# A change to a kernel

A Trainium2 kernel in Tile for eight cores. Each change is traced through the code before it is run; then its result is given, and at the end why.

## The inputs

From the reference program:

~~~python
kernel_name = 'mk_seq_preln_d1_jaxref_r8_515cb0'
~~~

The reference program's inputs, by name, type and shape, before any split over the cores:

~~~text
L0_attn_x: bfloat16 [8, 512, 256]
L0_attn_Wq: bfloat16 [256, 256]
L0_attn_bq: bfloat16 [256]
L0_attn_Wk: bfloat16 [64, 256]
L0_attn_bk: bfloat16 [64]
L0_attn_Wv: bfloat16 [64, 256]
L0_attn_bv: bfloat16 [64]
L0_attn_Wo: bfloat16 [256, 256]
L0_attn_bo: bfloat16 [256]
L0_ffn_gate_w: bfloat16 [64, 256]
L0_ffn_gu_w: bfloat16 [64, 128, 256]
L0_ffn_dp_w: bfloat16 [64, 256, 64]
L0_ffn_sh_gate_w: bfloat16 [64, 256]
L0_ffn_sh_up_w: bfloat16 [64, 256]
L0_ffn_sh_down_w: bfloat16 [256, 64]
L0_ffn_sh_gate1_w: bfloat16 [1, 256]
~~~

## The kernel

This version passes the check below.

~~~python
import contextlib
import numpy as np
import ml_dtypes
from concourse import mybir
import concourse.bass as bass
from concourse.libnrt import (
    PhysicalAddress,
    get_dma_mask_from_physical,
    logical_to_physical_core_id,
)
BF = mybir.dt.bfloat16
F32 = mybir.dt.float32
ACT = mybir.ActivationFunctionType
ALU = mybir.AluOpType
AX = mybir.AxisListType
ALL = ("core_a", "core_b", "hbm")
GROUPS = [list(range(8))]
T = 512
NEG = -1e30
HEADROOM = 75.0
L_MIN = 1e-29
def input_shard_spec():
    return {
        "L0_attn_x": (ALL, None, None),
        "L0_ffn_gu_w": (ALL, None, None),
        "L0_ffn_dp_w": (ALL, None, None),
    }
def _consts():
    ident = np.eye(128, dtype=np.float32)
    r = np.arange(128)
    perm = ((r[:, None] // 32 == r[None, :] // 32) & (r[:, None] % 16 == r[None, :] % 16)).astype(np.float32)
    src = np.concatenate([np.arange(16), np.arange(8, 16), np.arange(0, 8)])
    selq = np.zeros((128, 4, 2, 32), np.float32)
    selk = np.zeros((128, 4, 32), np.float32)
    for a in range(32):
        for j in range(4):
            selk[16 * j + src[a], j, a] = 1.0
            for g in range(4):
                if j < 2:
                    selq[64 * j + 16 * g + src[a], g, j, a] = 1.0
    fold = perm * (r[None, :] % 32 < 16)
    aug = (r[:, None] % 32 - 16 == np.arange(4)[None, :]).astype(np.float32)
    kone = -aug.sum(1, keepdims=True)
    first = (r[:, None] // 32 == r[None, :] // 32) & (r[:, None] % 32 < 16)
    seln = np.stack([first * aug[None, :, g] for g in range(4)], 1)
    mask_t = np.where(r[None, :] > r[:, None], NEG, 0.0)
    mats = np.concatenate([ident, selq.reshape(128, 256), selk.reshape(128, 128), aug, kone], 1)
    mats2 = np.concatenate([perm, fold, mask_t, mask_t.T, seln.reshape(128, 512), seln.sum(1) * 1.046875], 1)
    d = np.arange(8, dtype=np.float32)
    theta = (10000.0 ** (-2.0 * d / 16.0)).astype(np.float32)
    ang = np.arange(1, T + 1, dtype=np.float32)[None, :] * theta[:, None]
    cos = np.cos(ang)
    sin = np.sin(ang)
    cs = np.tile(np.concatenate([cos, cos, -sin, sin], 0), (4, 1))
    b = ml_dtypes.bfloat16
    return mats.astype(b), mats2.astype(b), cs.astype(b)
def kernel(tc, ins, outs):
    nc = tc.nc
    out = outs[0]
    mats_np, mats2_np, cs_np = _consts()
    mats_d = nc.inline_tensor(mats_np, name="kmats")
    mats2_d = nc.inline_tensor(mats2_np, name="kmats2")
    cs_d = nc.inline_tensor(cs_np, name="kcs")
    with contextlib.ExitStack() as es:
        pool = es.enter_context(tc.tile_pool(name="sb", bufs=1))
        work = es.enter_context(tc.tile_pool(name="wk", bufs=3))
        psum = es.enter_context(tc.tile_pool(name="ps", bufs=1, space=bass.MemoryType.PSUM))
        dram = es.enter_context(tc.tile_pool(name="dr", bufs=1, space=bass.MemoryType.DRAM))
        ET = mybir.EngineType
        def ps_tile(tag, shape, dt=F32):
            return psum.tile(shape, dt, tag=tag, name=tag, bufs={"gu": 3, "S": 3, "av": 1, "acc": 1}[tag])
        x = pool.tile([128, 4, 256], BF, name="x")
        xs = ins["L0_attn_x"].rearrange("o (c p) h -> p (o c) h", p=128)
        mats = pool.tile([128, 517], BF, name="mats")
        mats2 = pool.tile([128, 1152], BF, name="mats2")
        wq_n = pool.tile([128, 2, 256], BF, name="wq_n")
        wkv_n = pool.tile([64, 2, 256], BF, name="wkv_n")
        b_n = pool.tile([128, 3], BF, name="b_n")
        cs = pool.tile([128, T], BF, name="cs")
        gu_n = pool.tile([128, 8, 256], BF, name="gu_n")
        dp_n = pool.tile([128, 2, 8, 64], BF, name="dp_n")
        wo_n = pool.tile([128, 2, 256], BF, name="wo_n")
        gt_n = pool.tile([65, 256], BF, name="gt_n")
        sh_n = pool.tile([128, 256], BF, name="sh_n")
        sd_n = pool.tile([128, 2, 64], BF, name="sd_n")
        bvb = pool.tile([128, 64], BF, name="bvb")
        bob = pool.tile([128, 256], BF, name="bob")
        gus = ins["L0_ffn_gu_w"].rearrange("e i h -> i e h")
        nc.sync.dma_start(out=x[:], in_=xs)
        nc.scalar.dma_start(out=mats[:], in_=mats_d[:, :])
        nc.sync.dma_start(out=wq_n[:], in_=ins["L0_attn_Wq"].rearrange("(c p) h -> p c h", p=128))
        nc.scalar.dma_start(out=wkv_n[:, 0], in_=ins["L0_attn_Wk"][:, :])
        nc.scalar.dma_start(out=wkv_n[:, 1], in_=ins["L0_attn_Wv"][:, :])
        nc.sync.dma_start(out=gu_n[:, 0:4], in_=gus[:, 0:4])
        nc.scalar.dma_start(out=cs[:], in_=cs_d[:, :])
        nc.scalar.dma_start(out=mats2[:], in_=mats2_d[:, :])
        nc.sync.dma_start(out=gu_n[:, 4:8], in_=gus[:, 4:8])
        for ht in range(2):
            nc.sync.dma_start(
                out=dp_n[:, ht], in_=ins["L0_ffn_dp_w"][:, 128 * ht : 128 * ht + 128].rearrange("e p i -> p e i")
            )
        nc.gpsimd.dma_start(out=b_n[:, 0:2], in_=ins["L0_attn_bq"].rearrange("(c p) -> p c", p=128))
        nc.gpsimd.dma_start(out=b_n[0:64, 2:3], in_=ins["L0_attn_bk"][:].unsqueeze(1))
        nc.gpsimd.dma_start(out=bvb[:], in_=ins["L0_attn_bv"][:].partition_broadcast(128))
        nc.sync.dma_start(out=wo_n[:], in_=ins["L0_attn_Wo"].rearrange("(c p) h -> p c h", p=128))
        nc.sync.dma_start(out=bob[:], in_=ins["L0_attn_bo"][:].partition_broadcast(128))
        nc.sync.dma_start(out=gt_n[0:64], in_=ins["L0_ffn_gate_w"][:, :])
        nc.sync.dma_start(out=gt_n[64:65], in_=ins["L0_ffn_sh_gate1_w"][:, :])
        nc.sync.dma_start(out=sh_n[0:64], in_=ins["L0_ffn_sh_gate_w"][:, :])
        nc.sync.dma_start(out=sh_n[64:128], in_=ins["L0_ffn_sh_up_w"][:, :])
        nc.sync.dma_start(out=sd_n[:], in_=ins["L0_ffn_sh_down_w"].rearrange("(two p) i -> p two i", two=2))
        land = pool.tile([128, 8, 4, 256], BF, name="land")
        landf = land[:].rearrange("p a b c -> p (a b c)").bitcast(F32)
        nc.vector.memset(landf[:, 0:2400], 0.0)
        nc.gpsimd.memset(landf[:, 2400:4096], 0.0)
        mhalf = pool.tile([128, 1], F32, name="mhalf")
        nc.gpsimd.memset(mhalf[:], -0.5)
        va = pool.tile([128, 4, 4, 17], BF, name="va")
        nc.gpsimd.memset(va[:, :, :, 16:17], 1.0)
        ident = mats[:, 0:128]
        selq = mats[:, 128:384]
        selk = mats[0:64, 384:512]
        perm = mats2[:, 0:128]
        fold = mats2[:, 128:256]
        late_q = mats2[:, 256:384]
        late_k = mats2[:, 384:512]
        seln = mats2[:, 512:1024]
        selkn = mats2[:, 1024:1152]
        augc = pool.tile([128, 5], F32, name="augc")
        kone = augc[:, 4:5]
        mps = [pool.tile([128, 532], BF, name=f"mp{i}") for i in range(2)]
        for t in mps:
            nc.gpsimd.memset(t[:], 0.0)
        def transpose(dst_ps, src, k):
            nc.tensor.transpose(dst_ps, src, ident[0:k, 0:k])
        wg_m = [pool.tile([128, 1024], BF, name=f"wg_m{i}") for i in range(2)]
        wd_m = pool.tile([128, 1024], BF, name="wd_m")
        wg = [pool.tile([128, 8, 1024], BF, name=f"wg{i}") for i in range(2)]
        wd = pool.tile([128, 8, 1024], BF, name="wd")
        cc = es.enter_context(
            tc.collective(replica_groups=GROUPS, shared_outs=[wg[0][:], wg[1][:], wd[:], land[:]], sems=7)
        )
        def bcast(k, dst, src):
            inc = cc.remote_dma_broadcast_einops(dst[:], src[:], remote_sem=cc.sems[k], repeat="R p f -> S p R f")
            cc.wait_inc(cc.sems[k], inc, acquire=[dst[:]])
        def prep_gu(half):
            ps = ps_tile("gu", [128, 2, 2, 2, 2, 64], BF)
            for prl in range(2):
                for kt in range(2):
                    for e2 in range(2):
                        transpose(ps[:, prl, kt, :, e2, :], gu_n[:, 4 * half + 2 * prl + e2, kt * 128 : kt * 128 + 128], 128)
            pf = ps[:].rearrange("p a b c d e -> p (a b c d e)")
            nc.scalar.copy(wg_m[half][:, 0:512], pf[:, 0:512])
            nc.vector.tensor_copy(wg_m[half][:, 512:1024], pf[:, 512:1024])
            bcast(half, wg[half], wg_m[half])
        def prep_dp():
            ps = ps_tile("gu", [128, 4, 2, 128], BF)
            for pr in range(4):
                for tw in range(2):
                    transpose(ps[:, pr, tw], dp_n[:, tw, 2 * pr : 2 * pr + 2].rearrange("p a b -> p (a b)"), 128)
            pf = ps[:].rearrange("p a b c -> p (a b c)")
            nc.scalar.copy(wd_m[:, 0:512], pf[:, 0:512])
            nc.vector.tensor_copy(wd_m[:, 512:1024], pf[:, 512:1024])
            bcast(2, wd, wd_m)
        xb = pool.tile([128, 4, 256], F32, name="xb")
        xhT = pool.tile([128, 2, T], BF, name="xhT")
        xh1 = pool.tile([128, 4, 256], BF, name="xh1")
        mv1 = pool.tile([128, 4, 2], F32, name="mv1")
        rs1 = pool.tile([128, 4], F32, name="rs1")
        def ln1_stats(i0, i1):
            for i in range(i0, i1):
                st = work.tile([128, 6], F32, name="st")
                nc.vector.bn_stats(st[:], x[:, i])
                nc.vector.bn_aggr(mv1[:, i], st[:])
            n = i1 - i0
            ve = work.tile([128, 4], F32, name="ve1", bufs=2)
            nc.vector.tensor_scalar(ve[:, 0:n], mv1[:, i0:i1, 1], 1e-5, None, ALU.add)
            nc.gpsimd.tensor_tensor(rs1[:, i0:i1], ve[:, 0:n], mhalf[:].to_broadcast([128, n]), ALU.pow)
        def ln1(i):
            nc.vector.tensor_scalar(xh1[:, i], x[:, i], mv1[:, i, 0:1], rs1[:, i : i + 1], ALU.subtract, ALU.mult)
            ps = ps_tile("S", [128, 2, 128], BF)
            for kt in range(2):
                transpose(ps[:, kt], xh1[:, i, kt * 128 : (kt + 1) * 128], 128)
            nc.scalar.copy(xhT[:, :, i * 128 : (i + 1) * 128], ps[:])
        wqT = pool.tile([128, 2, 4, 128], BF, name="wqT")
        wkvT = pool.tile([128, 2, 192], BF, name="wkvT")
        bqk = pool.tile([128, 5], F32, name="bqk")
        def prep_qkv():
            nc.scalar.copy(augc[:], mats[:, 512:517])
            for kt in range(2):
                ps = ps_tile("S", [128, 4, 2, 64])
                for ot in range(2):
                    nc.tensor.matmul(
                        ps[:, :, ot], wq_n[:, ot, kt * 128 : kt * 128 + 128], selq, start=True, stop=True,
                        skip_group_check=True,
                    )
                wf = wqT[:, kt].rearrange("p a b -> p (a b)")
                pf = ps[:].rearrange("p a b c -> p (a b c)")
                if kt == 0:
                    nc.scalar.copy(wf, pf)
                else:
                    nc.vector.tensor_copy(wf, pf)
            ps = ps_tile("av", [128, 2, 192])
            for kt in range(2):
                sl = slice(kt * 128, kt * 128 + 128)
                nc.tensor.matmul(ps[:, kt, 0:128], wkv_n[:, 0, sl], selk, start=True, stop=True, skip_group_check=True)
                nc.tensor.matmul(
                    ps[:, kt, 128:192], wkv_n[:, 1, sl], ident[0:64, 0:64], start=True, stop=True, skip_group_check=True
                )
            nc.scalar.copy(wkvT[:], ps[:])
            ps = ps_tile("acc", [128, 5])
            for g in range(4):
                for ot in range(2):
                    nc.tensor.matmul(
                        ps[64 * ot : 64 * ot + 64, g : g + 1], selq[:, 64 * g : 64 * g + 64], b_n[:, ot : ot + 1],
                        start=True, stop=True, skip_group_check=True,
                    )
            nc.tensor.matmul(ps[:, 4:5], selk, b_n[0:64, 2:3], start=True, stop=True, skip_group_check=True)
            nc.vector.tensor_copy(bqk[:], ps[:])
        qT = pool.tile([128, 4, T], BF, name="qT")
        kT = pool.tile([128, T], BF, name="kT")
        kaug = pool.tile([128, T], BF, name="kaug")
        k32 = pool.tile([128, T], BF, name="k32")
        ksq = pool.tile([128, T], BF, name="ksq")
        qaug = pool.tile([128, 4, T], BF, name="qaug")
        def k_copies(t0, t1):
            sl = slice(t0, t1)
            ps = ps_tile("S", [128, t1 - t0])
            nc.tensor.matmul(ps[:], perm, k32[:, sl], start=True, stop=True)
            nc.scalar.copy(kT[:, sl], ps[:])
        def qkv(t0, t1, norms):
            n = t1 - t0
            sl = slice(t0, t1)
            ps = ps_tile("S", [128, n])
            for kt in range(2):
                nc.tensor.matmul(ps[:], wkvT[:, kt, 0:128], xhT[:, kt, sl], start=kt == 0, stop=kt == 1)
            nc.vector.scalar_tensor_tensor(k32[:, sl], ps[:], bqk[:, 4:5], cs[:, sl], ALU.add, ALU.mult)
            nc.scalar.activation(ksq[:, sl], ps[:], ACT.Square, bias=bqk[:, 4:5])
            yield
            sq = work.tile([128, 4, 384], BF, name="sq", bufs=1) if norms else None
            for g in range(4):
                pq = ps_tile("gu", [128, n])
                for kt in range(2):
                    nc.tensor.matmul(pq[:], wqT[:, kt, g], xhT[:, kt, sl], start=kt == 0, stop=kt == 1)
                nc.vector.scalar_tensor_tensor(qT[:, g, sl], pq[:], bqk[:, g : g + 1], cs[:, sl], ALU.add, ALU.mult)
                if norms:
                    nc.scalar.activation(sq[:, g, 0:n], pq[:], ACT.Square, bias=bqk[:, g : g + 1])
                if g == 0:
                    if not norms:
                        k_copies(t0, t1)
                    ps = ps_tile("S", [128, n])
                    nc.tensor.matmul(ps[:], fold, k32[:, sl], start=True, stop=True)
                    nc.scalar.activation(kaug[:, sl], ps[:], ACT.Identity, bias=kone)
                yield
            for i in range(t0 // 128, t1 // 128):
                pv = ps_tile("S", [128, 64])
                for kt in range(2):
                    nc.tensor.matmul(
                        pv[:], xhT[:, kt, i * 128 : (i + 1) * 128], wkvT[:, kt, 128:192], start=kt == 0, stop=kt == 1
                    )
                nc.vector.tensor_tensor(
                    va[:, i, :, 0:16],
                    pv[:].rearrange("p (j d) -> p j d", j=4),
                    bvb[:].rearrange("p (j d) -> p j d", j=4),
                    ALU.add,
                )
            yield
            if not norms:
                return
            nk = ps_tile("S", [128, 4, 128])
            nc.tensor.matmul(nk[:].rearrange("p a b -> p (a b)"), selkn, ksq[:], start=True, stop=True)
            km = work.tile([128, 4], F32, name="km", bufs=1)
            nc.vector.tensor_reduce(km[:], nk[:], AX.X, ALU.max)
            for i in range(1, 4):
                nc.vector.tensor_tensor(km[:, i : i + 1], km[:, i : i + 1], km[:, i - 1 : i], ALU.max)
            nq = ps_tile("S", [128, 3, 128])
            for g in range(4):
                nc.tensor.matmul(
                    nq[:].rearrange("p a b -> p (a b)"), seln[:, 128 * g : 128 * g + 128], sq[:, g], start=g == 0,
                    stop=g == 3,
                )
            b2 = work.tile([128, 3, 128], F32, name="b2", bufs=1)
            nc.vector.tensor_tensor(b2[:], nq[:], km[:, 1:4].unsqueeze(2).to_broadcast([128, 3, 128]), ALU.mult)
            c = [(s_ / 2 - 4 * HEADROOM, 0.5 / s_) for s_ in (400.0, 800.0, 1600.0)]
            u1 = work.tile([128, 3, 128], F32, name="u1", bufs=1)
            u2 = work.tile([128, 3, 128], F32, name="u2", bufs=1)
            nc.vector.tensor_scalar(u1[:], b2[:], c[0][1], c[0][0] - c[1][0], ALU.mult, ALU.add)
            nc.vector.scalar_tensor_tensor(u2[:], b2[:], c[1][1], u1[:], ALU.mult, ALU.min)
            yield
            nc.vector.tensor_scalar(u1[:], u2[:], c[1][0] - c[2][0], None, ALU.add)
            nc.vector.scalar_tensor_tensor(u2[:], b2[:], c[2][1], u1[:], ALU.mult, ALU.min)
            sh = work.tile([128, 3, 128], BF, name="sh", bufs=1)
            nc.vector.tensor_scalar(sh[:], u2[:], c[2][0], 0.0, ALU.add, ALU.max)
            yield
            for g in range(4):
                pf = ps_tile("S", [128, n])
                nc.tensor.matmul(pf[:], fold, qT[:, g, sl], start=True, stop=True)
                nc.vector.scalar_tensor_tensor(
                    qaug[:, g, sl], sh[:].rearrange("p a b -> p (a b)"), augc[:, g : g + 1], pf[:], ALU.mult, ALU.add
                )
                yield
        wsm = pool.tile([128, 2, 450], BF, name="wsm")
        sdT = pool.tile([64, 256], BF, name="sdT")
        def prep_small():
            ps = ps_tile("acc", [128, 2, 450], BF)
            for kt in range(2):
                sl = slice(kt * 128, (kt + 1) * 128)
                for ot in range(2):
                    transpose(ps[:, kt, ot * 128 : (ot + 1) * 128], wo_n[:, ot, sl], 128)
                transpose(ps[:, kt, 256:384], sh_n[:, sl], 128)
                transpose(ps[:, kt, 384:449], gt_n[:, sl], 65)
            nc.scalar.copy(wsm[:, :, 0:449], ps[:, :, 0:449])
            ps = ps_tile("S", [64, 2, 128], BF)
            for tw in range(2):
                transpose(ps[:, tw], sd_n[:, tw], 128)
            nc.vector.tensor_copy(sdT[:], ps[:].rearrange("p a b -> p (a b)"))
        woT = wsm[:, :, 0:256]
        shT = wsm[:, :, 256:384]
        gtT = wsm[:, :, 384:449]
        def true_max(i):
            q_sl = slice(i * 128, (i + 1) * 128)
            L = (i + 1) * 128
            nh = (4, 2, 1, 1)[i]
            mx = work.tile([128, 16], F32, name="mx", bufs=2)
            order = [(g, j) for g in range(0, 4, nh) for j in range(4)]
            for b0 in range(0, len(order), 3):
                batch = [(g, j, ps_tile("S", [128, nh, L])) for g, j in order[b0 : b0 + 3]]
                for h in range(nh):
                    for g, j, S in batch:
                        rows = slice(32 * j, 32 * j + 32)
                        nc.tensor.matmul(
                            S[:, h], qT[rows, g + h, q_sl], kT[rows, 0:L], start=h == 0, stop=False,
                            skip_group_check=True,
                        )
                for g, j, S in batch:
                    nc.tensor.matmul(
                        S[:, :, i * 128 : L], late_k, ident.unsqueeze(1).to_broadcast([128, nh, 128]),
                        start=False, stop=True, skip_group_check=True,
                    )
                    nc.vector.tensor_reduce(mx[:, 4 * j + g : 4 * j + g + nh], S[:], AX.X, ALU.max)
                yield
            mp = mps[i % 2]
            nc.vector.tensor_scalar(
                mp[:, 16:532].rearrange("p (g r) -> p g r", r=129)[:, :, 0:128:32],
                mx[:].rearrange("p (j g) -> p g j", g=4), 1.0, None, ALU.mult,
            )
            pm = ps_tile("S", [128, 4, 128])
            nc.tensor.matmul(pm[:], fold, qT[:, :, q_sl], start=True, stop=False, skip_group_check=True)
            for g in range(4):
                nc.tensor.matmul(
                    pm[:, g], mp[:, g * 128 : (g + 1) * 128], ident, start=False, stop=g == 3, skip_group_check=True
                )
            nc.scalar.copy(qaug[:, :, q_sl], pm[:])
            yield
        yall = pool.tile([128, 4, 16, 16], BF, name="yall")
        lall = pool.tile([128, 4, 16], F32, name="lall")
        def attention(i):
            q_sl = slice(i * 128, (i + 1) * 128)
            av = ps_tile("av", [128, 16, 17])
            def weigh(kt, j, P):
                for g in range(4):
                    nc.tensor.matmul(
                        av[:, 4 * j + g], P[:, g], va[:, kt, j],
                        start=(kt == i and j == 0 and g == 0), stop=(kt == 0), skip_group_check=True,
                    )
            prev = []
            units = [(kt, j) for kt in range(i, -1, -1) for j in range(4)]
            for b0 in range(0, len(units), 3):
                batch = [(kt, j, ps_tile("S", [128, 4, 128])) for kt, j in units[b0 : b0 + 3]]
                PT = work.tile([128, 3, 4, 128], BF, name="PT", bufs=4)
                for kt, j, S in batch:
                    rows = slice(32 * j, 32 * j + 32)
                    nc.tensor.matmul(
                        S[:], kaug[rows, kt * 128 : (kt + 1) * 128], qaug[rows, :, q_sl], start=True, stop=kt != i,
                        skip_group_check=True,
                    )
                for u, (kt, j, S) in enumerate(batch):
                    if kt == i:
                        nc.tensor.matmul(
                            S[:], late_q, ident.unsqueeze(1).to_broadcast([128, 4, 128]),
                            start=False, stop=True, skip_group_check=True,
                        )
                    nc.scalar.activation(PT[:, u], S[:], ACT.Exp, scale=0.25)
                for p in prev:
                    weigh(*p)
                prev = [(kt, j, PT[:, u]) for u, (kt, j, S) in enumerate(batch)]
                yield
            for p in prev:
                weigh(*p)
            nc.vector.tensor_scalar(lall[:, i], av[:, :, 16], 1e-30, None, ALU.max)
            rl = work.tile([128, 16], F32, name="rl")
            nc.vector.reciprocal(rl[:], lall[:, i])
            nc.vector.tensor_tensor(
                yall[:, i], av[:, :, 0:16], rl[:].unsqueeze(2).to_broadcast([128, 16, 16]), ALU.mult
            )
            yield
        x1 = pool.tile([128, 4, 256], F32, name="x1")
        x2T = pool.tile([128, 2, T], BF, name="x2T")
        wTd = dram.tile([4, 66, 128], BF, name="wTd")
        wb = [
            (pool.tile([128, 32, 128], BF, name=f"wb{k}"), pool.tile([64, 128], BF, name=f"wbs{k}")) for k in range(3)
        ]
        def post(i, wscale):
            pt = ps_tile("S", [128, 2, 128], BF)
            yf = yall[:, i].rearrange("p a b -> p (a b)")
            for c in range(2):
                transpose(pt[:, c], yf[:, c * 128 : (c + 1) * 128], 128)
            yT = work.tile([128, 2, 128], BF, name="yT")
            nc.scalar.copy(yT[:], pt[:])
            yield
            po = ps_tile("S", [128, 256])
            for c in range(2):
                nc.tensor.matmul(po[:], yT[:, c], woT[:, c], start=c == 0, stop=c == 1)
            nc.vector.tensor_tensor(x1[:, i], po[:], xb[:, i], ALU.add)
            xh = work.tile([128, 256], BF, name="xh")
            st = work.tile([128, 6], F32, name="st")
            nc.vector.bn_stats(st[:], x1[:, i])
            mv = work.tile([128, 2], F32, name="mv")
            nc.vector.bn_aggr(mv[:], st[:])
            ve = work.tile([128, 1], F32, name="ve")
            nc.vector.tensor_scalar(ve[:], mv[:, 1:2], 1e-5, None, ALU.add)
            rs = work.tile([128, 1], F32, name="rs")
            nc.gpsimd.tensor_tensor(rs[:], ve[:], mhalf[:], ALU.pow)
            yield
            nc.vector.tensor_scalar(xh[:], x1[:, i], mv[:, 0:1], rs[:], ALU.subtract, ALU.mult)
            yield
            pt = ps_tile("S", [128, 2, 128], BF)
            for c in range(2):
                transpose(pt[:, c], xh[:, c * 128 : (c + 1) * 128], 128)
            nc.scalar.copy(x2T[:, :, i * 128 : (i + 1) * 128], pt[:])
            yield
            pl = ps_tile("S", [128, 65])
            for c in range(2):
                nc.tensor.matmul(pl[:], x2T[:, c, i * 128 : (i + 1) * 128], gtT[:, c], start=c == 0, stop=c == 1)
            lg = work.tile([128, 65], F32, name="lg")
            nc.vector.tensor_copy(lg[:], pl[:])
            yield
            m8 = work.tile([128, 8], F32, name="m8")
            nc.vector.max(m8[:], lg[:, 0:64])
            nb = work.tile([128, 1], F32, name="nb1")
            nc.vector.tensor_scalar(nb[:], m8[:, 0:1], -1.0, None, ALU.mult)
            ex = work.tile([128, 64], F32, name="ex")
            nc.scalar.activation(ex[:], lg[:, 0:64], ACT.Exp, bias=nb[:], scale=1.0)
            sg = work.tile([128, 1], F32, name="sg")
            nc.scalar.activation(sg[:], lg[:, 64:65], ACT.Exp, scale=-1.0)
            yield
            mr = work.tile([128, 64], F32, name="mr")
            nc.vector.match_replace(mr[:], m8[:], lg[:, 0:64], 3e38)
            sel = work.tile([128, 64], F32, name="sel")
            sm = work.tile([128, 2], F32, name="sm")
            nc.vector.scalar_tensor_tensor(sel[:], mr[:], 3e38, ex[:], ALU.is_ge, ALU.mult, accum_out=sm[:, 0:1])
            nc.vector.tensor_scalar(sm[:, 1:2], sg[:], 1.0, None, ALU.add)
            rsm = work.tile([128, 2], F32, name="rsm")
            nc.vector.reciprocal(rsm[:], sm[:])
            w = work.tile([128, 65], BF, name="w")
            nc.vector.tensor_scalar(
                w[:, 0:64].rearrange("p (e2 pr) -> p pr e2", e2=2),
                sel[:].rearrange("p (pr e2) -> p pr e2", e2=2),
                rsm[:, 0:1], wscale, ALU.mult, ALU.mult,
            )
            nc.vector.tensor_scalar(w[:, 64:65], rsm[:, 1:2], wscale, None, ALU.mult)
            yield
            pw = ps_tile("S", [65, 128], BF)
            nc.tensor.transpose(pw[:], w[:], ident)
            wT = work.tile([65, 128], BF, name="wT")
            nc.scalar.copy(wT[:], pw[:])
            nc.sync.dma_start(out=wTd[i, 0:65], in_=wT[:])
            wbi, wbs = wb[i % 3]
            for e2 in range(2):
                nc.sync.dma_start(
                    out=wbi[64 * e2 : 64 * e2 + 64].rearrange("p a b -> p (a b)"),
                    in_=wTd[i, 32 * e2 : 32 * e2 + 32].rearrange("a b -> (a b)").partition_broadcast(64),
                )
            nc.sync.dma_start(out=wbs[:], in_=wTd[i, 64].partition_broadcast(64))
        res = pool.tile([128, 4, 256], BF, name="res")
        def experts(i, tanh, wlag=0):
            sl = slice(i * 128, (i + 1) * 128)
            wbi, wbs = wb[i % 3]
            acc = ps_tile("acc", [128, 256])
            groups = [(8, 0)] + [(rp, h) for h in range(2) for rp in range(4)]
            pend = []
            unweighted = []
            def weight(gi, t3, dst, src, wt):
                eng = nc.gpsimd if tanh else nc.vector
                eng.tensor_tensor(dst, src, wt, ALU.mult)
                pend.append((gi, t3))
            def down(gi, t3):
                rp, h = groups[gi]
                P, n = (64, 1) if rp == 8 else (128, 4)
                for q in range(n):
                    if rp == 8:
                        rw = sdT[:]
                    else:
                        r, pr = 2 * rp + q // 2, 2 * h + q % 2
                        rw = wd[:, r, 256 * pr : 256 * pr + 256]
                    nc.tensor.matmul(
                        acc[:], t3[0:P, q], rw, start=(gi == 0 and q == 0), stop=(gi == 8 and q == n - 1),
                        skip_group_check=True,
                    )
            for gi, (rp, h) in enumerate(groups):
                shared = rp == 8
                P, n = (64, 1) if shared else (128, 4)
                bank = []
                for ty in range(2):
                    ps = ps_tile("gu", [128, 4, 128])
                    bank.append(ps)
                    for q in range(n):
                        for kt in range(2):
                            if shared:
                                lw = shT[:, kt, ty * 64 : ty * 64 + 64]
                            else:
                                r, prl = 2 * rp + q // 2, q % 2
                                o = ((prl * 2 + kt) * 2 + ty) * 128
                                lw = wg[h][:, r, o : o + 128]
                            nc.tensor.matmul(
                                ps[0:P, q], lw, x2T[:, kt, sl], start=kt == 0, stop=kt == 1, skip_group_check=True
                            )
                gp, up = bank[0][0:P, 0:n], bank[1][0:P, 0:n]
                if shared:
                    wt = wbs[:].unsqueeze(1)
                    view = lambda t: t[0:P, 0:n]
                else:
                    wt = wbi[:].rearrange("p (r h q) t -> p r h q t", r=8, h=2)[:, 2 * rp : 2 * rp + 2, h]
                    view = lambda t: t[:].rearrange("p (a b) t -> p a b t", a=2)
                t2 = work.tile([128, 4, 128], BF, name="t2", bufs=7)
                t3 = work.tile([128, 4, 128], BF, name="t3", bufs=6)
                s = work.tile([128, 4, 128], BF, name="s", bufs=4)
                if tanh:
                    th = work.tile([128, 4, 128], BF, name="th", bufs=3)
                    nc.scalar.activation(th[0:P, 0:n], gp, ACT.Tanh, scale=0.5)
                    nc.vector.scalar_tensor_tensor(s[0:P, 0:n], th[0:P, 0:n], 1.0, gp, ALU.add, ALU.mult)
                    if True:
                        u = work.tile([128, 4, 128], BF, name="u", bufs=3)
                        nc.scalar.copy(u[0:P, 0:n], up)
                        nc.vector.tensor_tensor(t2[0:P, 0:n], s[0:P, 0:n], u[0:P, 0:n], ALU.mult)
                else:
                    nc.scalar.activation(s[0:P, 0:n], gp, ACT.Silu)
                    nc.vector.tensor_tensor(t2[0:P, 0:n], s[0:P, 0:n], up, ALU.mult)
                unweighted.append((gi, t3, view(t3), view(t2), wt))
                if len(unweighted) > wlag:
                    weight(*unweighted.pop(0))
                if len(pend) > 2:
                    down(*pend.pop(0))
                yield
            while unweighted or pend:
                if unweighted:
                    weight(*unweighted.pop(0))
                if len(pend) > 2 or not unweighted:
                    down(*pend.pop(0))
            nc.vector.tensor_tensor(res[:, i], acc[:], x1[:, i], ALU.add)
        ov = out.rearrange("b (c p) h -> p b c h", p=128)
        def send(i):
            recv = cc.sems[3 + i]
            for arm in tc.SwitchCoreId([mybir.EngineType.Pool], n=128):
                lg = arm.logical
                base, me = lg - lg % 8, lg % 8
                root = logical_to_physical_core_id(base, arm.node_id_4, trn_type="TRN2")
                pa = PhysicalAddress.from_phys(root, node_id=arm.node_id_4)
                if me != 0:
                    cc.remote_dma(
                        land[:, me, i], res[:, i], remote_sem=recv, pid=pa.pnc, routing_id=pa.rid,
                        dma_engine_mask=get_dma_mask_from_physical(arm.pa.phys, root),
                    )
                else:
                    tot = 0
                    for r in range(1, 8):
                        ph = logical_to_physical_core_id(base + r, arm.node_id_4, trn_type="TRN2")
                        tot += bin(get_dma_mask_from_physical(ph, root)).count("1")
                    cc.wait_inc(recv, tot, acquire=[land[:, :, i]])
            nc.sync.dma_start(out=ov[:, 0, i], in_=res[:, i])
            nc.sync.dma_start(out=ov[:, 1:8, i], in_=land[:, 1:8, i])
        def run(*gens):
            for _ in mix(*gens):
                pass
        def seq(*gens):
            for g in gens:
                for _ in g:
                    yield
        def mix(main, other=(), per=1.0):
            other = iter(other)
            due = 0.0
            for _ in main:
                due += per
                while due >= 1.0:
                    due -= 1.0
                    next(other, None)
                yield
        def drain(g):
            for _ in g:
                pass
        def step(g, n):
            for _ in range(n):
                next(g, None)
        def seq(*gens):
            for g in gens:
                for _ in g:
                    yield
        def mix(main, other, per):
            due = 0.0
            for _ in main:
                due += per
                while due >= 1.0:
                    due -= 1.0
                    next(other, None)
                yield
        def each(*fns):
            for f in fns:
                r = f()
                if r is not None:
                    yield from r
                else:
                    yield
        def add_bo():
            for i in range(4):
                nc.gpsimd.tensor_tensor(xb[:, i], x[:, i], bob[:], ALU.add)
        def check():
            lm = work.tile([128, 1], F32, name="lm", bufs=1)
            nc.vector.tensor_reduce(lm[:], lall[:, 1:4], AX.XY, ALU.min)
            bad = work.tile([128, 1], BF, name="bad", bufs=1)
            nc.vector.tensor_scalar(bad[:], lm[:], L_MIN, None, ALU.is_lt)
            yield
            pb = ps_tile("S", [1, 128], BF)
            nc.tensor.transpose(pb[:], bad[:], ident)
            nc.vector.tensor_reduce(flag[:], pb[:], AX.X, ALU.max)
            yield
        flag = pool.tile([1, 1], mybir.dt.int32, name="flag")
        ln1_stats(0, 1)
        ln1(0)
        prep_qkv()
        ln1_stats(1, 4)
        drain(qkv(0, 128, False))
        fill = each(
            lambda: prep_gu(0), lambda: prep_gu(1), prep_small, add_bo, lambda: prep_dp(), lambda: ln1(1),
            lambda: ln1(2), lambda: ln1(3), lambda: qkv(128, 512, True),
        )
        drain(seq(true_max(0), attention(0)))
        step(fill, 5)
        drain(post(0, 0.5))
        e0, e1, e2, e3 = (experts(i, i < 2, 0) for i in range(4))
        drain(fill)
        drain(attention(1))
        drain(post(1, 0.5))
        r2 = seq(attention(2), post(2, 1.0), attention(3), check())
        drain(mix(e0, r2, 1))
        drain(mix(e1, r2, 2))
        drain(r2)
        with tc.If(nc.values_load(flag[0:1, 0:1], min_val=0, max_val=1) > 0):
            k_copies(128, 512)
            for i in range(1, 4):
                drain(true_max(i))
                drain(attention(i))
                if i < 3:
                    drain(post(i, 0.5 * i))
            drain(experts(1, True))
        drain(mix(e2, post(3, 1.0), 2))
        step(e3, 2)
        send(0)
        send(1)
        step(e3, 2)
        send(2)
        drain(e3)
        send(3)
~~~

## The check

Each version is built for the chip and then run in the instruction-level simulator with its race detector on. The run must end, and the outputs must be finite and agree with the reference within bounds. A version can fail by a data race, a semaphore race, a deadlock, NaN or inf, wrong values, a read of memory that it has not written, or a refusal by the build. The simulator fills memory that was never written with NaN and refuses most reads of bytes that still belong to an earlier tile. Tile gives a tile its slot at its first write; tiles of one tag take their slots in the order in which the code first writes them, while other ready work may be reordered; a deadlock over slots is found when the kernel is built.

## Change 1, to the kernel above

~~~diff
--- before.py
+++ after.py
@@ -67,7 +67,10 @@
         psum = es.enter_context(tc.tile_pool(name="ps", bufs=1, space=bass.MemoryType.PSUM))
         dram = es.enter_context(tc.tile_pool(name="dr", bufs=1, space=bass.MemoryType.DRAM))
         ET = mybir.EngineType
+        redo = []
         def ps_tile(tag, shape, dt=F32):
+            if redo:
+                tag = {"gu": "S", "acc": "av"}.get(tag, tag)
             return psum.tile(shape, dt, tag=tag, name=tag, bufs={"gu": 3, "S": 3, "av": 1, "acc": 1}[tag])
         x = pool.tile([128, 4, 256], BF, name="x")
         xs = ins["L0_attn_x"].rearrange("o (c p) h -> p (o c) h", p=128)
@@ -178,7 +181,7 @@
             nc.gpsimd.tensor_tensor(rs1[:, i0:i1], ve[:, 0:n], mhalf[:].to_broadcast([128, n]), ALU.pow)
         def ln1(i):
             nc.vector.tensor_scalar(xh1[:, i], x[:, i], mv1[:, i, 0:1], rs1[:, i : i + 1], ALU.subtract, ALU.mult)
-            ps = ps_tile("S", [128, 2, 128], BF)
+            ps = ps_tile("gu", [128, 2, 128], BF)
             for kt in range(2):
                 transpose(ps[:, kt], xh1[:, i, kt * 128 : (kt + 1) * 128], 128)
             nc.scalar.copy(xhT[:, :, i * 128 : (i + 1) * 128], ps[:])
@@ -188,7 +191,7 @@
         def prep_qkv():
             nc.scalar.copy(augc[:], mats[:, 512:517])
             for kt in range(2):
-                ps = ps_tile("S", [128, 4, 2, 64])
+                ps = ps_tile("gu", [128, 4, 2, 64])
                 for ot in range(2):
                     nc.tensor.matmul(
                         ps[:, :, ot], wq_n[:, ot, kt * 128 : kt * 128 + 128], selq, start=True, stop=True,
@@ -200,7 +203,7 @@
                     nc.scalar.copy(wf, pf)
                 else:
                     nc.vector.tensor_copy(wf, pf)
-            ps = ps_tile("av", [128, 2, 192])
+            ps = ps_tile("gu", [128, 2, 192])
             for kt in range(2):
                 sl = slice(kt * 128, kt * 128 + 128)
                 nc.tensor.matmul(ps[:, kt, 0:128], wkv_n[:, 0, sl], selk, start=True, stop=True, skip_group_check=True)
@@ -208,7 +211,7 @@
                     ps[:, kt, 128:192], wkv_n[:, 1, sl], ident[0:64, 0:64], start=True, stop=True, skip_group_check=True
                 )
             nc.scalar.copy(wkvT[:], ps[:])
-            ps = ps_tile("acc", [128, 5])
+            ps = ps_tile("gu", [128, 5])
             for g in range(4):
                 for ot in range(2):
                     nc.tensor.matmul(
@@ -225,13 +228,13 @@
         qaug = pool.tile([128, 4, T], BF, name="qaug")
         def k_copies(t0, t1):
             sl = slice(t0, t1)
-            ps = ps_tile("S", [128, t1 - t0])
+            ps = ps_tile("gu", [128, t1 - t0])
             nc.tensor.matmul(ps[:], perm, k32[:, sl], start=True, stop=True)
             nc.scalar.copy(kT[:, sl], ps[:])
         def qkv(t0, t1, norms):
             n = t1 - t0
             sl = slice(t0, t1)
-            ps = ps_tile("S", [128, n])
+            ps = ps_tile("gu", [128, n])
             for kt in range(2):
                 nc.tensor.matmul(ps[:], wkvT[:, kt, 0:128], xhT[:, kt, sl], start=kt == 0, stop=kt == 1)
             nc.vector.scalar_tensor_tensor(k32[:, sl], ps[:], bqk[:, 4:5], cs[:, sl], ALU.add, ALU.mult)
@@ -248,12 +251,12 @@
                 if g == 0:
                     if not norms:
                         k_copies(t0, t1)
-                    ps = ps_tile("S", [128, n])
+                    ps = ps_tile("gu", [128, n])
                     nc.tensor.matmul(ps[:], fold, k32[:, sl], start=True, stop=True)
                     nc.scalar.activation(kaug[:, sl], ps[:], ACT.Identity, bias=kone)
                 yield
             for i in range(t0 // 128, t1 // 128):
-                pv = ps_tile("S", [128, 64])
+                pv = ps_tile("gu", [128, 64])
                 for kt in range(2):
                     nc.tensor.matmul(
                         pv[:], xhT[:, kt, i * 128 : (i + 1) * 128], wkvT[:, kt, 128:192], start=kt == 0, stop=kt == 1
@@ -267,13 +270,13 @@
             yield
             if not norms:
                 return
-            nk = ps_tile("S", [128, 4, 128])
+            nk = ps_tile("gu", [128, 4, 128])
             nc.tensor.matmul(nk[:].rearrange("p a b -> p (a b)"), selkn, ksq[:], start=True, stop=True)
             km = work.tile([128, 4], F32, name="km", bufs=1)
             nc.vector.tensor_reduce(km[:], nk[:], AX.X, ALU.max)
             for i in range(1, 4):
                 nc.vector.tensor_tensor(km[:, i : i + 1], km[:, i : i + 1], km[:, i - 1 : i], ALU.max)
-            nq = ps_tile("S", [128, 3, 128])
+            nq = ps_tile("gu", [128, 3, 128])
             for g in range(4):
                 nc.tensor.matmul(
                     nq[:].rearrange("p a b -> p (a b)"), seln[:, 128 * g : 128 * g + 128], sq[:, g], start=g == 0,
@@ -293,7 +296,7 @@
             nc.vector.tensor_scalar(sh[:], u2[:], c[2][0], 0.0, ALU.add, ALU.max)
             yield
             for g in range(4):
-                pf = ps_tile("S", [128, n])
+                pf = ps_tile("gu", [128, n])
                 nc.tensor.matmul(pf[:], fold, qT[:, g, sl], start=True, stop=True)
                 nc.vector.scalar_tensor_tensor(
                     qaug[:, g, sl], sh[:].rearrange("p a b -> p (a b)"), augc[:, g : g + 1], pf[:], ALU.mult, ALU.add
@@ -302,7 +305,7 @@
         wsm = pool.tile([128, 2, 450], BF, name="wsm")
         sdT = pool.tile([64, 256], BF, name="sdT")
         def prep_small():
-            ps = ps_tile("acc", [128, 2, 450], BF)
+            ps = ps_tile("gu", [128, 2, 450], BF)
             for kt in range(2):
                 sl = slice(kt * 128, (kt + 1) * 128)
                 for ot in range(2):
@@ -310,7 +313,7 @@
                 transpose(ps[:, kt, 256:384], sh_n[:, sl], 128)
                 transpose(ps[:, kt, 384:449], gt_n[:, sl], 65)
             nc.scalar.copy(wsm[:, :, 0:449], ps[:, :, 0:449])
-            ps = ps_tile("S", [64, 2, 128], BF)
+            ps = ps_tile("gu", [64, 2, 128], BF)
             for tw in range(2):
                 transpose(ps[:, tw], sd_n[:, tw], 128)
             nc.vector.tensor_copy(sdT[:], ps[:].rearrange("p a b -> p (a b)"))
@@ -367,7 +370,7 @@
             units = [(kt, j) for kt in range(i, -1, -1) for j in range(4)]
             for b0 in range(0, len(units), 3):
                 batch = [(kt, j, ps_tile("S", [128, 4, 128])) for kt, j in units[b0 : b0 + 3]]
-                PT = work.tile([128, 3, 4, 128], BF, name="PT", bufs=4)
+                PT = work.tile([128, 3, 4, 128], BF, name="PT", bufs=3)
                 for kt, j, S in batch:
                     rows = slice(32 * j, 32 * j + 32)
                     nc.tensor.matmul(
@@ -473,11 +476,17 @@
                 )
             nc.sync.dma_start(out=wbs[:], in_=wTd[i, 64].partition_broadcast(64))
         res = pool.tile([128, 4, 256], BF, name="res")
-        def experts(i, tanh, wlag=0):
+        def xp_tile(name, bufs):
+            if redo:
+                name, bufs = name + "_redo", {"t3": 4, "t2": 2}.get(name, 1)
+            return work.tile([128, 4, 128], BF, name=name, bufs=bufs)
+        def experts(i, tanh, wlag=0, part=None):
             sl = slice(i * 128, (i + 1) * 128)
             wbi, wbs = wb[i % 3]
             acc = ps_tile("acc", [128, 256])
             groups = [(8, 0)] + [(rp, h) for h in range(2) for rp in range(4)]
+            if part is not None:
+                groups = groups[:5] if part == 0 else groups[5:]
             pend = []
             unweighted = []
             def weight(gi, t3, dst, src, wt):
@@ -494,7 +503,7 @@
                         r, pr = 2 * rp + q // 2, 2 * h + q % 2
                         rw = wd[:, r, 256 * pr : 256 * pr + 256]
                     nc.tensor.matmul(
-                        acc[:], t3[0:P, q], rw, start=(gi == 0 and q == 0), stop=(gi == 8 and q == n - 1),
+                        acc[:], t3[0:P, q], rw, start=(gi == 0 and q == 0), stop=(gi == len(groups) - 1 and q == n - 1),
                         skip_group_check=True,
                     )
             for gi, (rp, h) in enumerate(groups):
@@ -522,15 +531,15 @@
                 else:
                     wt = wbi[:].rearrange("p (r h q) t -> p r h q t", r=8, h=2)[:, 2 * rp : 2 * rp + 2, h]
                     view = lambda t: t[:].rearrange("p (a b) t -> p a b t", a=2)
-                t2 = work.tile([128, 4, 128], BF, name="t2", bufs=7)
-                t3 = work.tile([128, 4, 128], BF, name="t3", bufs=6)
-                s = work.tile([128, 4, 128], BF, name="s", bufs=4)
+                t2 = xp_tile("t2", 5)
+                t3 = xp_tile("t3", 6)
+                s = xp_tile("s", 4)
                 if tanh:
-                    th = work.tile([128, 4, 128], BF, name="th", bufs=3)
+                    th = xp_tile("th", 3)
                     nc.scalar.activation(th[0:P, 0:n], gp, ACT.Tanh, scale=0.5)
                     nc.vector.scalar_tensor_tensor(s[0:P, 0:n], th[0:P, 0:n], 1.0, gp, ALU.add, ALU.mult)
                     if True:
-                        u = work.tile([128, 4, 128], BF, name="u", bufs=3)
+                        u = xp_tile("u", 3)
                         nc.scalar.copy(u[0:P, 0:n], up)
                         nc.vector.tensor_tensor(t2[0:P, 0:n], s[0:P, 0:n], u[0:P, 0:n], ALU.mult)
                 else:
@@ -547,7 +556,7 @@
                     weight(*unweighted.pop(0))
                 if len(pend) > 2 or not unweighted:
                     down(*pend.pop(0))
-            nc.vector.tensor_tensor(res[:, i], acc[:], x1[:, i], ALU.add)
+            nc.vector.tensor_tensor(x1[:, i] if part == 0 else res[:, i], acc[:], x1[:, i], ALU.add)
         ov = out.rearrange("b (c p) h -> p b c h", p=128)
         def send(i):
             recv = cc.sems[3 + i]
@@ -636,14 +645,16 @@
         drain(seq(true_max(0), attention(0)))
         step(fill, 5)
         drain(post(0, 0.5))
-        e0, e1, e2, e3 = (experts(i, i < 2, 0) for i in range(4))
+        e0a, e0b = (experts(0, True, part=k) for k in range(2))
+        e1, e2, e3 = (experts(i, i < 2) for i in range(1, 4))
         drain(fill)
         drain(attention(1))
         drain(post(1, 0.5))
         r2 = seq(attention(2), post(2, 1.0), attention(3), check())
-        drain(mix(e0, r2, 1))
-        drain(mix(e1, r2, 2))
+        drain(mix(e0a, r2, 1))
+        drain(mix(e1, r2, 3))
         drain(r2)
+        step(e0b, 2)
         with tc.If(nc.values_load(flag[0:1, 0:1], min_val=0, max_val=1) > 0):
             k_copies(128, 512)
             for i in range(1, 4):
@@ -651,8 +662,12 @@
                 drain(attention(i))
                 if i < 3:
                     drain(post(i, 0.5 * i))
+            redo.append(1)
             drain(experts(1, True))
-        drain(mix(e2, post(3, 1.0), 2))
+            redo.clear()
+        drain(e0b)
+        drain(post(3, 1.0))
+        drain(e2)
         step(e3, 2)
         send(0)
         send(1)
~~~

### Trace

1. The hunks in order.
 - `ps_tile` gains a remap under `redo`: gu→S, acc→av.
 - `ln1`, `prep_qkv`, `k_copies`, parts of `qkv` and `prep_small` move from S/av/acc to tag gu.
 - PT goes from 4 slots to 3.
 - `xp_tile` is new: t2 5 slots, t3 6, s 4, th 3, u 3. Under `redo` it uses `_redo` names with 2, 4, 1, 1, 1.
 - `experts` gains `part`, with `groups[:5]` or `groups[5:]`, and the stop flag uses `len(groups) - 1`.
 - The last add writes `x1[:, i]` for part 0.
 - The schedule becomes e0a mixed with r2, e1 mixed with r2 at 3, two steps of e0b, the If with `redo` set around its `experts(1, True)`, then e0b, post(3), e2, e3.

2. PSUM shapes. Tag gu now also holds [128,4,2,64] F32 = 2048 bytes, [128,2,192] F32 = 1536, [128,5], BF [128,2,450] = 1800, and nk at 2048. Each fits one 2 KiB bank. The tags sum to 3+3+1+1 = 8 banks, which the Trainium skill's PSUM page gives as the total. The remap adds no tag.

3. Can gu with 3 slots deadlock in the prelude? In `qkv(0,128,False)` the writes run ps (k), pq for g=0, the `k_copies` ps, the fold ps, pq for g=1. The k ps is read by the k32 and ksq instructions before pq. pq is read at once, and each later tile has its one reader right after its matmul. A fourth tile therefore waits only on readers issued earlier. In the norms pass nk is read by `tensor_reduce` before nq, and nq by the b2 product before pf. No gu tile is held over the first write of a third successor, so no cycle forms.

4. PT with 3 slots. `attention` writes PT for batch b, then `weigh` reads the PT of batch b-1. At most two are live, and batch b+1 takes the third slot. For attention(3), 16 units make 6 batches; the fourth PT waits for the readers of the first, issued in batch two. That closes.

5. The split. Part 0 has groups (8,0),(0,0)..(3,0). Downs start at gi=2 with gi=0, where `start=True` comes from the shared group with P=64; K is 64 but the output covers all 128 rows and 256 columns. The last is gi=4, q=3, stop. Part 1 has (0,1)..(3,1): gi=0 q=0 starts and gi=3 q=3 stops. Together they cover all nine groups once. `groups` is per generator, so `down` indexes the right list.

6. Is x1 read elsewhere after part 0 alters it? `x1[:, 0]` was read by post(0) for bn_stats and xh, drained before e0a starts, and x2T is already formed from it. e0a writes acc + x1 in place, element for element; e0b writes res[:,0] = acc + x1. The If runs post for 1 and 2 only, so slice 0 is not rewritten. The residual is counted once.

7. Mixing counts. e0a yields 5 times, advancing r2 by 5: attention(2) has 4 batches plus a final yield. e1 yields 9 times at 3, offering 27 steps; post(2) has 7, attention(3) 7, check 2. `drain(r2)` finishes any rest. wb[2] is written there while e1 reads wb[1]. Tag acc goes e0a, e1, e0b, e2, e3, each finished before the next one's first write.

8. What does e0b hold across the If? `step(e0b, 2)` runs gi=0 and 1. wlag is 0, so `weight` runs each time; pend reaches 2 and `len(pend) > 2` is false. acc has no write yet, so it owns no slot. Its four gu banks all have their readers issued; in traced order, two t3 slots stay owned until after the If. Would a nine-group `experts` inside the block ask for those? It uses `t3_redo`, so no. `k_copies` inside uses gu, whose readers precede the If.

9. Redo slots. t3_redo: pend holds 2 when a new t3 is written, then 3 before the pop, so at most 3 live against 4. t2_redo has 2, with its reader in the same step. s, th and u have 1 each, and their readers precede the next group's write. S serves two banks per group from three; the next up-bank waits for gp's readers, the Tanh and the multiply, already issued. acc→av takes the slot after attention(3)'s reads, and its own final add releases it. `redo.clear()` follows, and e0b's remaining tiles return to the normal tags.

10. wb[0]. e0b reads it to its end; post(3) rewrites it only after `drain(e0b)`, and Tile orders that DMA behind the reads. e3 reads the new contents. e2 reads wb[2] with scale 1.0 on either branch (0.5·2). e0b keeps post(0)'s 0.5 and uses tanh, so the scaling agrees. send(0) comes after res[:,0] is written.

11. Space grows: redo adds 9 tiles of 1024 = 9216 bytes; PT gives back 3072 and t2 2048; net +4096. Per partition, with rounding to 32:
 - The sb pool: inputs and constants through bob 17600; land to augc 16992; mp 2176; wg_m and wd_m 6144; wg and wd 49152; xb to rs1 8256; wqT, wkvT, bqk 2848; qT to qaug 12288; wsm and sdT 2336; yall and lall 2304; x1 and x2T 6144; wb 25344; res and flag 2080. Sum 153664.
 - The wk pool: small and post tiles with lm and bad 17280; PT 9216; t2, t3, s, th, u 21504; redo 9216. Sum 57216.
 - Total 210880. The Trainium skill's SBUF page gives 224 KiB less 16 KiB, about 208 KiB. It fits by about 1,900 bytes, a thin margin.

12. Engine legality. `weight` on gpsimd touches SBUF only; the remapped banks S and av are read by scalar and vector as gu and acc were. Every new tag is written before it is read: th by Tanh, u by the copy, s and t2 by vector, t3 by gpsimd in `weight`.

13. The riskiest new access is e0b's pair of t3 tiles held, in traced order, across the If while another `experts` runs inside. It is closed by `name, bufs = name + "_redo", ...`, with the acc remap beside it. No fault remains on the printed lines; the remaining doubt is the 2 KiB of SBUF margin. The forecast is that it passes.

Verdict before the run: it passes the check (chance of passing: 80 in 100).

### Result

The version passed the check.

## Why change 1 passed

A near version deadlocked:

~~~text
concourse.bass_interp.DeadlockException: Deadlock detected!
Tile t3_2170 (needed by I-1506, BassTileConditionalBlock from kernel.py::650) is waiting for a slot of tag 't3' (without tag= or offset=, a tile's tag is its name) of pool 'wk' (bufs=6); only 2 of that tag's slots are held (by t3_1455, t3_1483), but this control-flow block can't start until as many are free as its body uses.
If the tiles on a line above must be live at the same time, raise bufs= for their tag or give some of them another tag.
Core 0, ins I-2438, InstMatmult from kernel.py::517 deadlocked waiting for instruction I-2406, InstMatmult from kernel.py::517 to start in instruction I-2438
[cut]
~~~

From that version to this one (the hunks that bear on the fault; 2 others are left out):

~~~diff
--- before.py
+++ after.py
@@ -68,5 +68,8 @@
         dram = es.enter_context(tc.tile_pool(name="dr", bufs=1, space=bass.MemoryType.DRAM))
         ET = mybir.EngineType
+        redo = []
         def ps_tile(tag, shape, dt=F32):
+            if redo:
+                tag = {"gu": "S", "acc": "av"}.get(tag, tag)
             return psum.tile(shape, dt, tag=tag, name=tag, bufs={"gu": 3, "S": 3, "av": 1, "acc": 1}[tag])
         x = pool.tile([128, 4, 256], BF, name="x")
@@ -368,5 +371,5 @@
             for b0 in range(0, len(units), 3):
                 batch = [(kt, j, ps_tile("S", [128, 4, 128])) for kt, j in units[b0 : b0 + 3]]
-                PT = work.tile([128, 3, 4, 128], BF, name="PT", bufs=4)
+                PT = work.tile([128, 3, 4, 128], BF, name="PT", bufs=3)
                 for kt, j, S in batch:
                     rows = slice(32 * j, 32 * j + 32)
@@ -474,4 +477,8 @@
             nc.sync.dma_start(out=wbs[:], in_=wTd[i, 64].partition_broadcast(64))
         res = pool.tile([128, 4, 256], BF, name="res")
+        def xp_tile(name, bufs):
+            if redo:
+                name, bufs = name + "_redo", {"t3": 4, "t2": 2}.get(name, 1)
+            return work.tile([128, 4, 128], BF, name=name, bufs=bufs)
         def experts(i, tanh, wlag=0, part=None):
             sl = slice(i * 128, (i + 1) * 128)
@@ -525,13 +532,13 @@
                     wt = wbi[:].rearrange("p (r h q) t -> p r h q t", r=8, h=2)[:, 2 * rp : 2 * rp + 2, h]
                     view = lambda t: t[:].rearrange("p (a b) t -> p a b t", a=2)
-                t2 = work.tile([128, 4, 128], BF, name="t2", bufs=7)
-                t3 = work.tile([128, 4, 128], BF, name="t3", bufs=6)
-                s = work.tile([128, 4, 128], BF, name="s", bufs=4)
+                t2 = xp_tile("t2", 5)
+                t3 = xp_tile("t3", 6)
+                s = xp_tile("s", 4)
                 if tanh:
-                    th = work.tile([128, 4, 128], BF, name="th", bufs=3)
+                    th = xp_tile("th", 3)
                     nc.scalar.activation(th[0:P, 0:n], gp, ACT.Tanh, scale=0.5)
                     nc.vector.scalar_tensor_tensor(s[0:P, 0:n], th[0:P, 0:n], 1.0, gp, ALU.add, ALU.mult)
                     if True:
-                        u = work.tile([128, 4, 128], BF, name="u", bufs=3)
+                        u = xp_tile("u", 3)
                         nc.scalar.copy(u[0:P, 0:n], up)
                         nc.vector.tensor_tensor(t2[0:P, 0:n], s[0:P, 0:n], u[0:P, 0:n], ALU.mult)
@@ -653,7 +661,11 @@
                 drain(true_max(i))
                 drain(attention(i))
-                drain(post(i, 0.5 if i < 2 else 1.0))
+                if i < 3:
+                    drain(post(i, 0.5 * i))
+            redo.append(1)
             drain(experts(1, True))
+            redo.clear()
         drain(e0b)
+        drain(post(3, 1.0))
         drain(e2)
         step(e3, 2)
~~~

The riskiest place is `step(e0b, 2)` before the `tc.If`. Two groups of `experts(0, True, part=1)` allocate two t3 tiles. `if len(pend) > 2` is not yet met, so their `down` matmuls are traced after the block; in the near version the body's `experts` first writes its own `acc` tile ahead of e0b's, so the `down` matmuls come after the block and the tiles keep their slots across it.

The deciding rule is the near version's message: a control-flow block cannot start until as many slots of a tag are free as its body uses. The body's `experts(1, True)` has nine groups, and there it drew t3 from the same tag with `bufs=6`. The message shows two slots held, `t3_1455` and `t3_1483`, so at most four were free. They are likely e0b's two tiles. The block waited on tiles freed only after it.

Now `redo.append(1)` precedes that call and `xp_tile` names its tile `t3_redo` with 4 slots, where at most 3 are live. The block no longer asks for t3.

PT and t2 shrank to make room for the 9216 extra bytes. The trace's total is 210880 of about 212,800 bytes. With the near version's PT and t2 counts it would be 216000 (not run). In the kernel before the change, `drain(mix(e0, r2, 1))` and `drain(mix(e1, r2, 2))` ran both generators to their end before the block, so no t3 was held across it.

On a chip. No chip run of this version is shown, and a pass in the simulator leaves that open.

The trace in hindsight. The forecast was right. Step 8 decided it: "two t3 slots stay owned until after the If", which matches the two names in the message, and "It uses `t3_redo`, so no". It treats this as a clash of slots. The message's stricter rule, that the whole block waits until its slots are free, is not stated there, but the conclusion holds. Step 9's at most 3 live against 4 recounts correctly. Step 11's sums recount to 153664, 57216 and 210880, and the pass settles its doubt over the thin margin.

To carry over. When a generator is left half-run across a `tc.If` in Tile, list the tiles it still holds and check that the block's body uses other tags, or leaves enough free slots. Add up SBUF for any new tags.
